# A change to a kernel

A Trainium2 kernel in raw Bass. Each change is traced through the code before it is run; then its result is given, and at the end why.

## The inputs

The reference program's inputs, by name, type and shape:

~~~text
L0_attn_u: float32 [2, 2048, 512]
L0_attn_in_proj_w: float32 [512, 2192]
L0_attn_conv_weight: float32 [4, 1024]
L0_attn_conv_bias: float32 [1024]
L0_attn_A_log: float32 [16]
L0_attn_dt_bias: float32 [16]
L0_attn_D_param: float32 [16]
L0_attn_norm_scale: float32 [1024]
L0_attn_out_proj_w: float32 [1024, 512]
L0_ffn_SU_ug: float32 [512]
L0_ffn_SU_dp: float32 [2048]
L0_ffn_Wscale_ug: float32 [4096]
L0_ffn_Wscale_dp: float32 [512]
L0_ffn_W_up: float32 [2048, 512]
L0_ffn_W_gate: float32 [2048, 512]
L0_ffn_W_down: float32 [512, 2048]
~~~

## The kernel

This version passes the check below. Parts that the changes do not touch are left out, as marked.

~~~python
import concourse.bass as bass
from concourse import mybir
from contextlib import ExitStack
F32 = mybir.dt.float32
F16 = mybir.dt.float16
BF16 = mybir.dt.bfloat16
I32 = mybir.dt.int32
AX_X = mybir.AxisListType.X
ALU = mybir.AluOpType
ACT = mybir.ActivationFunctionType
P = 128
BATCH, SEQ, DM = 2, 2048, 512
DI, NS, NH, HD, TAPS = 1024, 64, 16, 64, 4
DPROJ = 2 * DI + 2 * NS + NH
FF = 2048
TB = 256
NT = TB // P
NBLK = SEQ // TB
NBLOCKS = BATCH * NBLK
KD = DM // P
CX = DI // P
KF = FF // P
BC0 = 2 * DI
NBC = 2 * NS + NH
LN_EPS, RMS_EPS = 1e-5, 1e-6
LA_MIN = -1000.0
RSQRT_SEED = float(0x5F3759DF - (1 << 22) + (1 << 30))
PEAK = 2.0 ** 15
XN_SCALE = 2.0 ** 11
H_SCALE = PEAK / DM
Y_SCALE = PEAK / 1024
H_UNDO = 0.5 * H_SCALE / (PEAK * XN_SCALE) ** 2
WI_GROUPS = [((0, DI), 0), ((DI, DI), 2), ((BC0, 2 * NS), 4), ((BC0 + 2 * NS, NH), 5)]
TIMELINE = """
# ... lines 35 to 40 left out
F6 D4 dec03 vw01 int01 st00
F7 D5 itr01 st01 ssq0 dq10 dq11
F8 D6 dec10 z00
F9 D7 z01 dec11 vw10
F10 D8 int10 yt00 yt01
F11 D9 itr10 O0 st10 dq12 dq13
F12 D10 dec12 dec13 vw11 ln
F13 D11 int11 itr11 st11 ssq1
z10 F14 D12 z11
F15 D13 xt0 xt1 yt10 D14 yt11 D15 O1 fin
""".split()
PREPARATION = {-1: "sq0 ba0 bb0", 0: "nq0", 1: "nb0", 2: "nq1", 3: "nb1 nq2", 4: "nb2 nq3", 5: "nb3 nq4", 6: "nb4 nq5", 7: "nb5 ws wi0",
               8: "dsc0 wi1", 9: "dsc1", 10: "dsc2 wi2", 11: "dsc3", 12: "wi3", 14: "dsq0", 15: "dsq1", 16: "dsq2", 17: "dsq3",
               18: "dx0", 19: "dx1", 20: "dx2", 21: "dx3", 28: "pk",
               33: "wo0", 34: "wo1", 35: "wo2", 36: "wo3", 37: "wo4", 38: "wo5", 39: "wo6", 40: "wo7"}
RING_READER = {"bc": "dve", "xp": "act", "qk": "act", "cs": "act", "G": "dve", "vt": "act", "dec": "act",
               "int": "dve", "itr": "dve", "st": "dve", "z": "dve", "yt": "dve", "xt": "dve"}
BANKS = 4
def kind(step):
    return step.rstrip("0123456789")
def index(step):
    return [int(c) for c in step[len(kind(step)):]]
RING = [s for s in TIMELINE if kind(s) in RING_READER]
NR = len(RING)
NR_ACT = sum(RING_READER[kind(s)] == "act" for s in RING)
NR_DVE = NR - NR_ACT
def filled(step):
    return RING.index(step) + 1
def emptied(step):
    who = RING_READER[kind(step)]
    return sum(RING_READER[kind(s)] == who for s in RING[:RING.index(step) + 1])
def before(step):
    n = RING.index(step)
    if n >= BANKS:
        return RING[n - BANKS], 0
    return [s for m, s in enumerate(RING) if m % BANKS == n][-1], 1
def program(nc, u, in_w, conv_w, conv_b, a_log, dt_bias, d_param, norm_scale, out_w,
# ... lines 78 to 81 left out
    gate_v = w_gate.rearrange("(g t p) k -> g p t k", t=4, p=P)
    down_v = w_down.rearrange("(t p) k -> p t k", p=P)
    GR = FF // DM
    ctx = ExitStack()
    with ctx:
        def sem(name):
            return ctx.enter_context(nc.semaphore(name))
        def sb(name, shape, dt=F32):
            return ctx.enter_context(nc.sbuf_tensor(name, shape, dt))
        banks = [ctx.enter_context(nc.psum_tensor(f"bank{n}", [P, 512], F32)) for n in range(8)]
        wi = sb("wi", [P, KD, 2, DPROJ], F16)
        wug = sb("wug", [P, KD, 2, 2 * FF], F16)
        wd = sb("wd", [P, KF, 2, DM], F16)
        wo = sb("wo", [P, CX, 2, DM], F16)
        conv = sb("conv", [P, (TAPS + 1) * CX])
        row3 = sb("row3", [P, 3, NH])
        ident = sb("ident", [P, P])
        upto = sb("upto", [P, P])
        after = sb("after", [P, P])
        ones = sb("ones", [P, P])
        upto16 = sb("upto16", [P, P], F16)
        after16 = sb("after16", [P, P], F16)
        gate_scale = sb("gate_scale", [P, KF])
        scal = sb("scal", [P, 5])
        S_BC, S_DT, S_Z, S_Y, S_OUT = (scal[:, n:n + 1] for n in range(5))
        WS_UG, WS_DP, SU_UG, SU_DP, NORM, CONVW, CONVB = 0, 32, 36, 40, 56, 64, 96
        vec_loaded, bcast_loaded, wi_loaded, wo_loaded, wo_early = (sem(n) for n in ("vec_loaded", "bcast_loaded", "wi_loaded", "wo_loaded", "wo_early"))
        down_loaded = sem("down_loaded")
        consts_made, cols_filled, cols_ready = sem("consts_made"), sem("cols_filled"), sem("cols_ready")
        had_ready, negexp_ready = sem("had_ready"), sem("negexp_ready")
        nat_loaded, nat_squared, half_done, mixed_done, mixed_used = (sem(n) for n in ("nat_loaded", "nat_squared", "half_done", "mixed_done", "mixed_used"))
        wt_filled, wt_copied, hw_filled, hw_high, hw_stored = (sem(n) for n in ("wt_filled", "wt_copied", "hw_filled", "hw_high", "hw_stored"))
        piece_squared, piece_summed, norms_filled, norms_taken = (sem(n) for n in ("piece_squared", "piece_summed", "norms_filled", "norms_taken"))
        wi_scales, wi_high, wi_split, down_squared, down_scaled, down_mixed, down_last = (sem(n) for n in ("wi_scales", "wi_high", "wi_split", "down_squared", "down_scaled", "down_mixed", "down_last"))
        peaks_ready, peaks_turned, peaks_diag, peaks_filled, all_scales, wo_high = (sem(n) for n in ("peaks_ready", "peaks_turned", "peaks_diag", "peaks_filled", "all_scales", "wo_high"))
        prepared = sem("prepared")
        with ExitStack() as prep:
            def tmp(name, shape, dt=F32):
                return prep.enter_context(nc.sbuf_tensor(name, shape, dt))
            big = tmp("big", [P, 4 * FF])
            down_nat = big[:, :].rearrange("p (t k) -> p t k", t=4)
            pair = tmp("pair", [P, 2, 4, DM])
            wo_nat = pair[:, :, :, :].rearrange("p s t n -> p (s t) n")
            wo32 = wo[:, :, :, :].rearrange("p a s n -> p (a s n)").bitcast(F32).rearrange("p (s t n) -> p s t n", s=2, t=4)
            nat, half = pair[:, 0, :, :], pair[:, 1, :, :]
            mixed = [wo32[:, n, :, :] for n in range(2)]
            down_mix = wd[:, :, :, :].rearrange("p a s n -> p (a s n)").bitcast(F32).rearrange("p (t k) -> p t k", t=4)
            zx_nat = [[wug[:, a, s, FF:2 * FF].bitcast(F32) for s in range(2)] for a in range(KD)]
            bc_nat = tmp("bc_nat", [P, KD, NBC])
            wi_flat = wi[:, :, :, :].rearrange("p a s n -> p (a s n)")
            wo_first = wi_flat[:, 0:2 * CX * DM].bitcast(F32).rearrange("p (a n) -> p a n", a=CX)
# ... lines 133 to 141 left out
            pw = tmp("pw", [P, 32])
            nat_scale = tmp("nat_scale", [P, 36])
            gu = tmp("gu", [P, KF])
            cmax = tmp("cmax", [P, 7])
# ... lines 146 to 151 left out
            UG_UNITS = 2 * GR * KD
            UNITS = UG_UNITS + KF
            def down_stage(stage):
                return (down_nat, down_mix) if stage % 2 == 0 else (down_mix, down_nat)
            def wi_src(a, col, w):
                if col >= BC0:
                    return bc_nat[:, a, col - BC0:col - BC0 + w]
                return zx_nat[a][col // DI][:, col % DI:col % DI + w]
            NORM_BLOCKS = [[(wo_first[:, a, :], cols[:, NORM + a:NORM + a + 1]) for a in range(CX)]]
            NORM_BLOCKS += [[(wi_src(a, c, w), 1.0) for a in range(KD)]
                            for c, w in [(c, 512) for c in range(0, BC0, 512)] + [(BC0, NBC)]]
            PIECE = [sum(len(b) for b in NORM_BLOCKS[:n]) for n in range(len(NORM_BLOCKS) + 1)]
            steps = {n: [] for n in range(-1, UNITS)}
            for n, what in PREPARATION.items():
                steps[n] += what.split()
            for g in range(1, 2 * GR):
                steps[max(4 * g - 6, -1)] += [f"sq{g}", f"ba{g}"]
                steps[max(4 * g - 5, 0)] += [f"bb{g}"]
            ORDER = steps[-1] + ["T0"]
            for n in range(UNITS):
                ORDER += ([f"T{n + 1}"] if n + 1 < UNITS else []) + [f"H{n}"] + steps[n]
            def parse(step):
                k = kind(step)
                return k, int(step[len(k):] or 0)
            block = ctx.enter_context(nc.Block())
            @block.sync
            def _(sp):
                def load_group(g):
                    sp.dma_start(nat, (up_v[g] if g < GR else gate_v[g - GR])).then_inc(nat_loaded, 16)
                for at, rows, src in ((WS_UG, 32, ws_ug), (WS_DP, 4, ws_dp), (SU_UG, 4, su_ug), (SU_DP, 16, su_dp), (NORM, 8, norm_scale), (CONVB, 8, conv_b)):
                    sp.dma_start(vec[at:at + rows, :], src.rearrange("(r p) -> r p", p=P)).then_inc(vec_loaded, 16)
                sp.dma_start(vec[CONVW:CONVW + 32, :], conv_w.rearrange("j (r p) -> (j r) p", p=P)).then_inc(vec_loaded, 16)
                for n, row in enumerate((dt_bias, a_log, d_param)):
                    sp.dma_start(brow[0:1, n * NH:(n + 1) * NH], row.rearrange("(a h) -> a h", a=1)).then_inc(bcast_loaded, 16)
                sp.dma_start(wo_first, out_w.rearrange("(a p) n -> p a n", p=P)).then_inc(wo_early, 16)
                for g in range(1, 2 * GR):
                    sp.wait_ge(nat_squared, g)
                    sp.wait_ge(half_done, g)
                    load_group(g)
                    if g == 1:
                        in_v = in_w.rearrange("(a p) n -> p a n", p=P)
                        for s in range(2):
                            sp.dma_start(wug[:, :, s, FF:2 * FF].bitcast(F32), in_v[:, :, s * DI:(s + 1) * DI]).then_inc(wi_loaded, 16)
                        sp.dma_start(bc_nat[:, :, :], in_v[:, :, BC0:DPROJ]).then_inc(wi_loaded, 16)
                    if g in (2, 3):
                        t = 2 * (g - 2)
                        sp.dma_start(down_nat[:, t:t + 2, :], down_v[:, t:t + 2, :]).then_inc(down_loaded, 16)
                sp.wait_ge(nat_squared, 2 * GR)
                sp.wait_ge(mixed_done, 2 * GR)
                sp.dma_start(wo_nat, out_w.rearrange("(a p) n -> p a n", p=P)).then_inc(wo_loaded, 16)
                sp.sem_inc(prepared, 1)
            @block.gpsimd
            def _(pool):
                pool.memset(ones[:, :], 1.0)
                pool.memset(ones16[:, :], 1.0)
                pool.memset(ident[:, :], 0.0)
                pool.iota(hi0, [[0, P]], base=0, channel_multiplier=1)
                pool.iota(hi1, [[1, P]], base=0, channel_multiplier=0).then_inc(consts_made, 1)
                pool.wait_ge(consts_made, 1)
                pool.affine_select(out=ident[:, :], in_=ident[:, :], compare_op=ALU.not_equal, fill=1.0,
                                   base=0, pattern=[[-1, P]], channel_multiplier=1)
                pool.affine_select(out=upto[:, :], in_=ones[:, :], compare_op=ALU.is_ge, fill=0.0,
                                   base=0, pattern=[[1, P]], channel_multiplier=-1)
                pool.affine_select(out=after[:, :], in_=ones[:, :], compare_op=ALU.is_gt, fill=0.0,
                                   base=0, pattern=[[-1, P]], channel_multiplier=1).then_inc(consts_made, 1)
                pool.wait_ge(consts_made, 2)
                pool.tensor_copy(upto16[:, :], upto[:, :])
                pool.tensor_copy(after16[:, :], after[:, :]).then_inc(consts_made, 1)
                pool.wait_ge(down_scaled, KD - 1)
                for stage in range(4):
                    if stage:
                        pool.wait_ge(down_mixed, stage)
                    if stage == 1:
                        pool.wait_ge(down_squared, KD - 1)
                    a, b = down_stage(stage)
                    va, vb = (x[:, 0:KD - 1, :].rearrange("p t (m c w) -> p (t m) c w", c=2, w=P << stage) for x in (a, b))
                    pool.tensor_tensor(vb[:, :, 0, :], va[:, :, 0, :], va[:, :, 1, :], ALU.add)
                    pool.tensor_tensor(vb[:, :, 1, :], va[:, :, 0, :], va[:, :, 1, :], ALU.subtract).then_inc(down_mixed, 1)
                pool.sem_inc(prepared, 1)
            @block.scalar
            def _(act):
                act.dma_start(nat, up_v[0]).then_inc(nat_loaded, 16)
                act.wait_ge(cols_filled, 1)
                nc.scalar.activation(cols[:, 0:104], banks[6][:, 0:104], ACT.Copy)
                nc.scalar.activation(row3[:, 0, :], banks[6][:, 128:128 + NH], ACT.Copy)
                nc.scalar.activation(row3[:, 1, :], banks[6][:, 128 + NH:128 + 2 * NH], ACT.Exp)
                nc.scalar.activation(row3[:, 2, :], banks[6][:, 128 + 2 * NH:128 + 3 * NH], ACT.Copy).then_inc(negexp_ready, 1)
                act.wait_ge(cols_ready, 1)
                for step in ORDER:
                    k, n = parse(step)
                    if k == "sq":
                        act.drain()
                        act.wait_ge(nat_loaded, 16 * (n + 1))
                        if n >= GR:
                            act.wait_ge(norms_taken, 6)
                        for t in range(4):
                            if n < GR:
                                dump = wug[:, t, 0, n * 512:(n + 1) * 512].bitcast(BF16)
                            else:
                                dump = banks[6 + t % 2][:, :]
                                if t == 2:
                                    act.drain()
                            ins = nc.scalar.activation(dump, nat[:, t, :], ACT.Square,
                                                       scale=cols[:, 4 * n + t:4 * n + t + 1], accum_out=nsq[:, 4 * n + t:4 * n + t + 1])
                        ins.then_inc(nat_squared, 1)
                    elif k == "nq":
                        if n == 0:
                            act.wait_ge(wo_early, 16)
                        if n == 1:
                            act.wait_ge(wi_loaded, 3 * 16)
                        for m, (src, scale) in enumerate(NORM_BLOCKS[n], PIECE[n]):
                            if m >= 8:
                                act.wait_ge(piece_summed, m - 7)
                            nc.scalar.activation(square[m % 8][:, 0:src.shape[-1]], src, ACT.Square, scale=scale).then_inc(piece_squared, 1)
                    elif k == "T":
                        act.wait_ge(wt_filled, n + 1)
                        if n >= 2:
                            act.wait_ge(hw_filled, n - 1)
                        nc.scalar.activation(wt[n % 2][:, :], banks[n % 2][:, :], ACT.Copy).then_inc(wt_copied, 1)
                    elif k == "H":
                        act.wait_ge(hw_filled, n + 1)
                        g, a = divmod(n, KD)
                        if n < UG_UNITS:
                            if n == GR * KD:
                                act.wait_ge(wi_split, 1)
                            dst, sc = wug[:, a, 0, g * 512:(g + 1) * 512], cols[:, SU_UG + a:SU_UG + a + 1]
                        else:
                            a = n - UG_UNITS
                            dst, sc = wd[:, a, 0, :], down_store[:, a:a + 1]
                        nc.scalar.activation(dst, banks[2 + n % 4][:, :], ACT.Copy, scale=sc).then_inc(hw_high, 1)
                    elif k == "wi":
                        act.wait_ge(wi_scales, 1)
                        for (c, w), s in WI_GROUPS:
                            ins = nc.scalar.activation(wi[:, n, 0, c:c + w], wi_src(n, c, w), ACT.Copy, scale=glob[:, s:s + 1])
                        ins.then_inc(wi_high, 1)
                    elif k == "dsq":
                        act.drain()
                        act.wait_ge(down_scaled, n + 1)
                        act.wait_ge(wi_split, 1)
                        nc.scalar.activation(wug[:, KD - 1, 0, FF:2 * FF].bitcast(BF16), down_nat[:, n, :], ACT.Square,
                                             scale=float(FF) ** 0.5, accum_out=nsq[:, 32 + n:33 + n]).then_inc(down_squared, 1)
                    elif k == "pk":
                        act.wait_ge(all_scales, 1)
                    elif k == "wo":
                        act.wait_ge(wo_loaded, 16)
                        act.wait_ge(mixed_used, 2 * GR)
                        nc.scalar.activation(wo[:, n, 0, :], wo_nat[:, n, :], ACT.Copy, scale=wo_store[:, n:n + 1]).then_inc(wo_high, 1)
                act.drain().then_inc(prepared, 1)
            @block.vector
            def _(dve):
# ... lines 302 to 304 left out
                for s in (4, 2, 1):
                    nc.vector.tensor_scalar(hi0, hi2, s, None, ALU.logical_shift_right)
                    dve.drain()
                    nc.vector.tensor_tensor(hi2, hi0, hi2, ALU.bitwise_xor)
                    dve.drain()
                nc.vector.tensor_scalar(hi0, hi2, 1, None, ALU.bitwise_and)
                dve.drain()
                nc.vector.tensor_scalar(had[:, :], hi0, -2.0, 1.0, ALU.mult, ALU.add).then_inc(had_ready, 1)
                def power_above(sq, out):
                    s, o = sq.bitcast(I32), out.bitcast(I32)
                    nc.vector.tensor_scalar(o, s, 23, None, ALU.logical_shift_right)
                    dve.drain()
                    nc.vector.tensor_scalar(o, o, 129.0, None, ALU.add)
                    dve.drain()
                    nc.vector.tensor_scalar(o, o, 1, 23, ALU.logical_shift_right, ALU.logical_shift_left)
                    dve.drain()
                def inverse_power(x, out):
                    nc.vector.tensor_scalar(out.bitcast(I32), x.bitcast(I32), -1.0, float(254 << 23), ALU.mult, ALU.add)
                    dve.drain()
                def butterfly(src, dst, w):
                    vs = src.rearrange("p t (m c w) -> p (t m) c w", c=2, w=w)
                    vd = dst.rearrange("p t (m c w) -> p (t m) c w", c=2, w=w)
                    nc.vector.tensor_tensor(vd[:, :, 0, :], vs[:, :, 0, :], vs[:, :, 1, :], ALU.add)
                    return nc.vector.tensor_tensor(vd[:, :, 1, :], vs[:, :, 0, :], vs[:, :, 1, :], ALU.subtract)
                def peaks():
# ... lines 330 to 333 left out
                    nc.vector.reduce_max(peak[:, 1:2], nsq[:, 32:36], AX_X).then_inc(peaks_ready, 1)
                    nc.vector.tensor_scalar(gate_scale[:, :], pw[:, KF:2 * KF], 0.5 * undo, None, ALU.mult)
                    dve.wait_ge(peaks_turned, 1)
                    nc.vector.reduce_max(peak2[:, 0:1], banks[6][0:2, 0:P], AX_X)
                    dve.drain()
                    nc.vector.tensor_scalar(peak2[:, 1:3], ident[0:2, 0:2], peak2[:, 0:1], None, ALU.mult).then_inc(peaks_diag, 1)
                    dve.wait_ge(peaks_filled, 1)
                    nc.vector.tensor_copy(glob[:, 8:10], banks[7][:, 0:2])
# ... lines 342 to 346 left out
                    dve.drain()
                    nc.vector.tensor_scalar(glob[:, 10:11], glob[:, 10:11], 1.0 / (H_SCALE * PEAK), None, ALU.mult)
                    nc.vector.tensor_scalar(glob[:, 11:12], glob[:, 11:12], 1.0 / (Y_SCALE * PEAK), None, ALU.mult)
                    dve.drain()
                    nc.vector.tensor_tensor(S_OUT, glob[:, 10:11], glob[:, 11:12], ALU.max)
                    dve.drain()
                    inverse_power(S_OUT, glob[:, 12:13])
                    inverse_power(cpw[:, 0:1], glob[:, 13:14])
                    nc.vector.tensor_scalar(glob[:, 14:15], glob[:, 12:13], 1.0 / H_SCALE, None, ALU.mult)
                    nc.vector.scalar_tensor_tensor(glob[:, 15:16], cpw[:, 0:1], 1.0 / Y_SCALE, glob[:, 12:13], ALU.mult, ALU.mult)
                    nc.vector.scalar_tensor_tensor(S_Y, glob[:, 13:14], Y_SCALE, S_Z, ALU.mult, ALU.mult)
                    dve.drain()
                    nc.vector.scalar_tensor_tensor(down_store[:, :], gu[:, :], glob[:, 14:15], cols[:, SU_DP:SU_DP + KF], ALU.mult, ALU.mult)
                    nc.vector.tensor_scalar(wo_store[:, :], cols[:, NORM:NORM + CX], glob[:, 15:16], None, ALU.mult).then_inc(all_scales, 1)
                    dve.wait_ge(all_scales, 1)
                undo = 1.0 / (PEAK * XN_SCALE)
                for step in ORDER:
                    k, n = parse(step)
                    if k == "ba":
                        dve.wait_ge(nat_loaded, 16 * (n + 1))
                        butterfly(nat, half, P).then_inc(half_done, 1)
                        if n == 0:
                            dve.wait_ge(negexp_ready, 1)
                            nc.vector.tensor_scalar(row3[:, 1, :], row3[:, 1, :], -1.0, None, ALU.mult)
                            nc.vector.tensor_scalar(conv[:, :], cols[:, CONVW:CONVW + (TAPS + 1) * CX], 0.5, None, ALU.mult)
                            nc.vector.tensor_scalar(nat_scale[:, 32:36], cols[:, WS_DP:WS_DP + 4], float(FF) ** -0.5, None, ALU.mult).then_inc(cols_ready, 1)
                    elif k == "bb":
                        dve.wait_ge(nat_squared, n + 1)
                        c = slice(4 * n, 4 * n + 4)
                        power_above(nsq[:, c], pw[:, c])
                        if n >= 2:
                            dve.wait_ge(mixed_used, n - 1)
                        butterfly(half, mixed[n % 2], 2 * P)
                        inverse_power(pw[:, c], nat_scale[:, c])
                        nc.vector.scalar_tensor_tensor(nat_scale[:, c], nat_scale[:, c], PEAK * float(DM) ** -0.5, cols[:, c], ALU.mult, ALU.mult)
                        dve.drain()
                        for t in range(4):
                            ins = nc.vector.tensor_scalar(mixed[n % 2][:, t, :], mixed[n % 2][:, t, :], nat_scale[:, 4 * n + t:4 * n + t + 1], None, ALU.mult)
                        ins.then_inc(mixed_done, 1)
                    elif k == "H":
                        dve.wait_ge(hw_high, n + 1)
                        g, a = divmod(n, KD)
                        if n < UG_UNITS:
                            dst, sc = wug[:, a, :, g * 512:(g + 1) * 512], cols[:, SU_UG + a:SU_UG + a + 1]
                        else:
                            a = n - UG_UNITS
                            dst, sc = wd[:, a, :, :], down_store[:, a:a + 1]
                        nc.vector.scalar_tensor_tensor(dst[:, 1, :], banks[2 + n % 4][:, :], sc, dst[:, 0, :], ALU.mult, ALU.subtract).then_inc(hw_stored, 1)
                    elif k == "nb":
                        dve.wait_ge(norms_filled, n + 1)
                        o = banks[6 + n % 2]
                        if n == 5:
                            nc.vector.reduce_max(cmax[:, 4:5], o[:, 0:2 * NS], AX_X)
                            ins = nc.vector.reduce_max(cmax[:, 5:6], o[:, 2 * NS:NBC], AX_X)
                        else:
                            col = 6 if n == 0 else n - 1
                            ins = nc.vector.reduce_max(cmax[:, col:col + 1], o[:, :], AX_X)
                        ins.then_inc(norms_taken, 1)
                    elif k == "ws":
# ... lines 406 to 410 left out
                        inverse_power(cpw[:, 0:6], glob[:, 0:6])
                        nc.vector.tensor_scalar(glob[:, 0:6], glob[:, 0:6], PEAK, None, ALU.mult).then_inc(wi_scales, 1)
                        nc.vector.tensor_scalar(S_BC, cpw[:, 4:5], undo, None, ALU.mult)
                        nc.vector.tensor_scalar(S_DT, cpw[:, 5:6], undo, None, ALU.mult)
                        nc.vector.tensor_scalar(S_Z, cpw[:, 0:1], 0.5 * undo, None, ALU.mult)
                        nc.vector.tensor_scalar(glob[:, 6:7], cpw[:, 2:3], undo, None, ALU.mult)
                        dve.drain()
                        nc.vector.tensor_scalar(conv[:, 0:TAPS * CX], conv[:, 0:TAPS * CX], glob[:, 6:7], None, ALU.mult)
                    elif k == "wi":
                        dve.wait_ge(wi_high, n + 1)
                        for (c, w), s in WI_GROUPS:
                            ins = nc.vector.scalar_tensor_tensor(wi[:, n, 1, c:c + w], wi_src(n, c, w), glob[:, s:s + 1], wi[:, n, 0, c:c + w],
                                                                 ALU.mult, ALU.subtract)
                        if n == KD - 1:
                            ins.then_inc(wi_split, 1)
                            dve.wait_ge(wi_split, 1)
                    elif k == "dsc":
                        dve.wait_ge(down_loaded, 16 * (n // 2 + 1))
                        nc.vector.tensor_scalar(down_nat[:, n, :], down_nat[:, n, :], nat_scale[:, 32 + n:33 + n], None, ALU.mult).then_inc(down_scaled, 1)
                    elif k == "dx":
                        dve.drain()
                        if n == 1:
                            dve.wait_ge(down_squared, KD)
                        a, b = down_stage(n)
                        butterfly(a[:, KD - 1:KD, :], b[:, KD - 1:KD, :], P << n).then_inc(down_last, 1)
                    elif k == "pk":
                        peaks()
                    elif k == "wo":
                        dve.wait_ge(wo_high, n + 1)
                        nc.vector.scalar_tensor_tensor(wo[:, n, 1, :], wo_nat[:, n, :], wo_store[:, n:n + 1], wo[:, n, 0, :], ALU.mult, ALU.subtract)
                dve.drain().then_inc(prepared, 1)
            @block.tensor
            def _(pe):
# ... lines 444 to 450 left out
                for step in ORDER:
# ... lines 452 to 459 left out
                                             start=m == PIECE[n], stop=m == PIECE[n + 1] - 1).then_inc(piece_summed, 1)
                        pe.wait_ge(piece_summed, PIECE[n + 1])
                        pe.sem_inc(norms_filled, 1)
                    elif k == "T":
                        g, a = divmod(n, KD)
                        if n < UG_UNITS:
                            if a == 0:
                                pe.wait_ge(mixed_done, g + 1)
                            src = mixed[g % 2]
                        else:
                            a = n - UG_UNITS
                            pe.wait_ge(down_mixed, 4)
                            pe.wait_ge(down_last, 4)
                            src = down_nat
                        if n >= 2:
                            pe.wait_ge(wt_copied, n - 1)
                        for t in range(4):
                            ins = nc.tensor.transpose(banks[n % 2][:, t * P:(t + 1) * P], src[:, t, a * P:(a + 1) * P], ident[:, :])
                        ins.then_inc(wt_filled, 1)
                        if n < UG_UNITS and a == KD - 1:
                            pe.wait_ge(wt_filled, n + 1)
                            pe.sem_inc(mixed_used, 1)
                    elif k == "H":
                        pe.wait_ge(wt_copied, n + 1)
                        if n >= 4:
                            pe.wait_ge(hw_stored, n - 3)
                        nc.tensor.matmul(banks[2 + n % 4][:, :], had[:, :], wt[n % 2][:, :], start=True, stop=True).then_inc(hw_filled, 1)
                    elif k == "pk":
                        pe.wait_ge(peaks_ready, 1)
                        pe.wait_ge(norms_taken, 6)
# ... lines 490 to 495 left out
        rs = sb("rs", [P, 4, NT])
        xnT = sb("xnT", [P, KD, 2, TB], F16)
        xc = [sb(f"xc{n}", [P, 2, TAPS - 1 + TB]) for n in range(2)]
        halo = sb("halo", [P, CX, TAPS - 1])
# ... lines 500 to 518 left out
        M = [Mx[:, n, :, :] for n in range(2)]
# ... lines 520 to 530 left out
        acc = banks[6:8]
        ring_filled, act_emptied, dve_emptied = sem("ring_filled"), sem("act_emptied"), sem("dve_emptied")
        ug_filled, h_ready, h_used = sem("ug_filled"), sem("h_ready"), sem("h_used")
        acc_filled, acc_emptied = sem("acc_filled"), sem("acc_emptied")
        tanh_gate, tanh_conv, tanh_z = sem("tanh_gate"), sem("tanh_conv"), sem("tanh_z")
        raw_ready, exps_done, ln_done, kq_ready = sem("raw_ready"), sem("exps_done"), sem("ln_done"), sem("kq_ready")
        conv_done, vT_ready, dr_ready, M_ready = sem("conv_done"), sem("vT_ready"), sem("dr_ready"), sem("M_ready")
        state_ready, vw_ready, y_ready, ssq_ready, yg_ready = (sem(n) for n in ("state_ready", "vw_ready", "y_ready", "ssq_ready", "yg_ready"))
        xn_ready, out_ready = sem("xn_ready"), sem("out_ready")
        h_whole, h_high, xn_high, y_high = sem("h_whole"), sem("h_high"), sem("xn_high"), sem("y_high")
        x_loaded, res_loaded, out_stored = sem("x_loaded"), sem("res_loaded"), sem("out_stored")
        def position(step):
            return ring[RING.index(step) % BANKS]
        def bcast(ap, n):
            return ap.unsqueeze(len(ap.shape)).to_broadcast(list(ap.shape) + [n])
        @block.sync
        def _(sp):
            sp.wait_ge(prepared, 5)
            sp.dma_start(xin[:, :, :], x_v[0]).then_inc(x_loaded, 16)
            def step(i, following):
                sp.wait_ge(ring_filled, (i + 1) * NR + filled("vt3"))
                sp.dma_start(xin[:, :, :], x_v[following]).then_inc(x_loaded, 16)
                sp.wait_ge(ring_filled, (i + 1) * NR + filled("itr11"))
                sp.dma_start(res[:, :, :], x_v[i]).then_inc(res_loaded, 16)
                sp.wait_ge(out_ready, (i + 1) * NT)
                sp.dma_start(out_v[i], res[:, :, :]).then_inc(out_stored, 16)
            sp.sem_inc(out_stored, 16)
            with sp.Fori(0, NBLOCKS - 1) as i:
                step(i, i + 1)
            step(NBLOCKS - 1, 0)
            sp.wait_ge(x_loaded, 16 * (NBLOCKS + 1))
            sp.wait_ge(out_stored, 16 * (NBLOCKS + 1))
        @block.tensor
        def _(pe):
# ... lines 565 to 568 left out
            def bank(i, s):
                prior, ago = before(s)
                reader, count = (act_emptied, NR_ACT) if RING_READER[kind(prior)] == "act" else (dve_emptied, NR_DVE)
                pe.wait_ge(reader, (i + 1 - ago) * count + emptied(prior))
                return position(s)
            def transpose_x(i, s):
                j, = index(s)
                pe.wait_ge(xn_ready, (i + 1) * NT + j + 1)
                o = bank(i, s)
                for a in range(KD):
                    ins = nc.tensor.transpose(o[:, a * P:(a + 1) * P], xin[:, j, a * P:(a + 1) * P], ident[:, :])
                ins.then_inc(ring_filled, 1)
            def products(out, pairs, first=True, last=True):
                for n, (lhsT, rhs) in enumerate(pairs):
                    ins = nc.tensor.matmul(out, lhsT, rhs, start=first and n == 0, stop=last and n == len(pairs) - 1)
                return ins
            def three(lhsT, rhs):
                return [(lhsT(0), rhs(0)), (lhsT(0), rhs(1)), (lhsT(1), rhs(0))]
            def body(i):
                for s in TIMELINE:
                    k, at = kind(s), index(s)
                    if k == "bc":
                        pe.wait_ge(dve_emptied, i * NR_DVE + emptied("xt1"))
                        o = bank(i, s)
                        for j in range(NT):
                            ins = products(o[:, j * NBC:(j + 1) * NBC],
                                           [pq for a in range(KD) for pq in three(lambda u: xnT[:, a, u, j * P:(j + 1) * P], lambda u: wi[:, a, u, BC0:DPROJ])])
                        ins.then_inc(ring_filled, 1)
                    elif k == "xp":
                        o = bank(i, s)
                        for c in range(2):
                            col = DI + (2 * at[0] + c) * P
                            ins = products(o[:, c * TB:(c + 1) * TB],
                                           [pq for a in range(KD) for pq in three(lambda u: wi[:, a, u, col:col + P], lambda u: xnT[:, a, u, :])])
                        ins.then_inc(ring_filled, 1)
                    elif k == "F":
# ... lines 605 to 701 left out
        def _(act):
# ... lines 703 to 706 left out
            def copy_xn(i, s):
                j, = index(s)
                act.wait_ge(ring_filled, (i + 1) * NR + filled(s))
                nc.scalar.activation(xnT[:, :, 0, j * P:(j + 1) * P], position(s)[:, :].rearrange("p (a t) -> p a t", a=KD),
                                     ACT.Copy, scale=XN_SCALE).then_inc(xn_high, 1)
            def body(i):
                def ring_has(s):
                    act.wait_ge(ring_filled, (i + 1) * NR + filled(s))
                    return position(s)
                for s in TIMELINE:
                    k, at = kind(s), index(s)
                    if k == "xp":
                        o = ring_has(s)
                        act.wait_ge(conv_done, (i + 1) * 4 + at[0] - 1)
                        nc.scalar.activation(xc[at[0] % 2][:, :, TAPS - 1:],
                                             o[:, :].rearrange("p (c t) -> p c t", c=2), ACT.Copy).then_inc(act_emptied, 1)
                    elif k == "elu":
                        act.wait_ge(raw_ready, i + 2)
# ... lines 725 to 732 left out
                    elif k == "F":
# ... lines 734 to 736 left out
                        nc.scalar.activation(tg[c % 2][:, :], ug[c % 2][:, 0:TB], ACT.Tanh,
                                             scale=gate_scale[:, c:c + 1]).then_inc(tanh_gate, 1)
                        act.wait_ge(h_used, (i + 1) * KF + c - 2)
                        act.wait_ge(h_whole, (i + 1) * KF + c + 1)
                        nc.scalar.activation(h[c % 3][:, 0, :], tg[c % 2][:, :], ACT.Copy).then_inc(h_high, 1)
                    elif k == "qk":
                        o = ring_has(s)
                        nc.scalar.activation(qkT[:, :, :, :].rearrange("n a t p -> n (a t p)"), o[0:NS, :], ACT.Copy).then_inc(act_emptied, 1)
                    elif k == "cs":
                        o = ring_has(s)
# ... lines 747 to 749 left out
                    elif k == "vt":
                        o = ring_has(s)
                        nc.scalar.activation(v[:, :, 2 * at[0] * P:(2 * at[0] + 2) * P],
                                             o[:, :].rearrange("p (t c) -> p t c", t=NT), ACT.Copy).then_inc(act_emptied, 1)
                    elif k == "dec":
                        c, q = at
# ... lines 756 to 766 left out
                    elif k == "z":
                        act.drain()
                        o = ring_has(s)
                        act.wait_ge(yg_ready, (i + 1) * 4 + 2 * at[0] + at[1])
                        nc.scalar.activation(zt[:, :], o[:, :], ACT.Tanh, scale=S_Z).then_inc(tanh_z, 1)
                    elif k == "yt":
                        o = ring_has(s)
                        nc.scalar.activation(yT[:, 4 * at[1]:4 * at[1] + 4, 0, :],
                                             o[:, :].rearrange("p (a t) -> p a t", a=4), ACT.Copy).then_inc(y_high, 1)
                    elif k == "xt":
                        copy_xn(i, s)
# ... lines 778 to 818 left out
        def _(dve):
# ... lines 820 to 824 left out
            def rsqrt(xh, y, a):
                nc.vector.tensor_scalar(a.bitcast(I32), xh.bitcast(I32), 1, None, ALU.logical_shift_right)
                dve.drain()
                nc.vector.tensor_scalar(y.bitcast(I32), a.bitcast(I32), -1.0, RSQRT_SEED, ALU.mult, ALU.add)
                dve.drain()
                for _ in range(3):
                    for j in range(xh.shape[-1]):
                        c = slice(j, j + 1)
                        nc.vector.tensor_scalar(a[:, c], y[:, c], y[:, c], xh[:, c], ALU.mult, ALU.mult)
                    dve.drain()
                    nc.vector.scalar_tensor_tensor(y, a, 1.5, y, ALU.add, ALU.mult)
                    dve.drain()
# ... lines 837 to 850 left out
            def body(i):
                def ring_has(s):
                    dve.wait_ge(ring_filled, (i + 1) * NR + filled(s))
                    return position(s)
                for s in TIMELINE:
# ... lines 856 to 879 left out
                    elif k == "cv":
                        n = at[0]
                        dve.wait_ge(act_emptied, (i + 1) * NR_ACT + emptied(f"xp{n}"))
                        dve.wait_ge(ring_filled, (i + 1) * NR + (0 if n < 2 else filled(f"vt{n - 2}")))
                        x = xc[n % 2]
                        nc.vector.tensor_copy(x[:, :, 0:TAPS - 1], halo[:, 2 * n:2 * n + 2, :])
# ... lines 886 to 976 left out
            def low_xn(i, s):
                j, = index(s)
                dve.wait_ge(xn_high, (i + 1) * NT + j + 1)
                part = xnT[:, :, :, j * P:(j + 1) * P]
                nc.vector.scalar_tensor_tensor(part[:, :, 1, :], position(s)[:, :].rearrange("p (a t) -> p a t", a=KD), XN_SCALE,
                                               part[:, :, 0, :], ALU.mult, ALU.subtract).then_inc(dve_emptied, 1)
# ... lines 983 to 993 left out
_INS = ["u", "in_proj_w", "conv_weight", "conv_bias", "A_log", "dt_bias", "D_param", "norm_scale", "out_proj_w"]
_FFN = ["SU_ug", "SU_dp", "Wscale_ug", "Wscale_dp", "W_up", "W_gate", "W_down"]
def kernel(**inputs):
# ... lines 997 to 1002 left out
    for name in [f"L0_attn_{n}" for n in _INS] + [f"L0_ffn_{n}" for n in _FFN]:
        a = _np.ascontiguousarray(inputs[name])
        arrays[f"in_{name}_dram"] = a
        args.append(nc.dram_tensor(f"in_{name}_dram", a.shape, _mybir.dt.from_np(a.dtype), kind="ExternalInput").ap())
    shape = inputs["L0_attn_u"].shape
    out = nc.dram_tensor("out_0_dram", shape, _mybir.dt.float32, kind="ExternalOutput").ap()
# ... lines 1009 to 1012 left out
~~~

## The check

Each version is built for the chip and then run in the instruction-level simulator with its race detector on. The run must end, and the outputs must be finite and agree with the reference within bounds. A version can fail by a data race, a semaphore race, a deadlock, NaN or inf, wrong values, a read of memory that it has not written, or a refusal by the build. The simulator fills memory that was never written with NaN and refuses most reads of bytes that still belong to an earlier tile.

## Change 1, to the kernel above

~~~diff
--- before.py
+++ after.py
@@ -50,8 +50,8 @@
 F15 D13 xt0 xt1 yt10 D14 yt11 D15 O1 fin
 """.split()
 PREPARATION = {-1: "sq0 ba0 bb0", 0: "nq0", 1: "nb0", 2: "nq1", 3: "nb1 nq2", 4: "nb2 nq3", 5: "nb3 nq4", 6: "nb4 nq5", 7: "nb5 ws wi0",
-               8: "dsc0 wi1", 9: "dsc1", 10: "dsc2 wi2", 11: "dsc3", 12: "wi3", 14: "dsq0", 15: "dsq1", 16: "dsq2", 17: "dsq3",
-               18: "dx0", 19: "dx1", 20: "dx2", 21: "dx3", 28: "pk",
+               8: "wi1", 10: "wi2", 12: "dsc3 wi3", 15: "dsq0", 16: "dsq1", 17: "dsq2", 18: "dsq3",
+               20: "dx0", 21: "dx1", 24: "dx2", 25: "dx3", 28: "pk",
                33: "wo0", 34: "wo1", 35: "wo2", 36: "wo3", 37: "wo4", 38: "wo5", 39: "wo6", 40: "wo7"}
 RING_READER = {"bc": "dve", "xp": "act", "qk": "act", "cs": "act", "G": "dve", "vt": "act", "dec": "act",
                "int": "dve", "itr": "dve", "st": "dve", "z": "dve", "yt": "dve", "xt": "dve"}
@@ -106,10 +106,10 @@
         S_BC, S_DT, S_Z, S_Y, S_OUT = (scal[:, n:n + 1] for n in range(5))
         WS_UG, WS_DP, SU_UG, SU_DP, NORM, CONVW, CONVB = 0, 32, 36, 40, 56, 64, 96
         vec_loaded, bcast_loaded, wi_loaded, wo_loaded, wo_early = (sem(n) for n in ("vec_loaded", "bcast_loaded", "wi_loaded", "wo_loaded", "wo_early"))
-        down_loaded = sem("down_loaded")
+        down_loaded = [sem("down_loaded0"), sem("down_loaded1")]
         consts_made, cols_filled, cols_ready = sem("consts_made"), sem("cols_filled"), sem("cols_ready")
         had_ready, negexp_ready = sem("had_ready"), sem("negexp_ready")
-        nat_loaded, nat_squared, half_done, mixed_done, mixed_used = (sem(n) for n in ("nat_loaded", "nat_squared", "half_done", "mixed_done", "mixed_used"))
+        nat_loaded, nat_squared, half_done, mixed_whole, mixed_done, mixed_used = (sem(n) for n in ("nat_loaded", "nat_squared", "half_done", "mixed_whole", "mixed_done", "mixed_used"))
         wt_filled, wt_copied, hw_filled, hw_high, hw_stored = (sem(n) for n in ("wt_filled", "wt_copied", "hw_filled", "hw_high", "hw_stored"))
         piece_squared, piece_summed, norms_filled, norms_taken = (sem(n) for n in ("piece_squared", "piece_summed", "norms_filled", "norms_taken"))
         wi_scales, wi_high, wi_split, down_squared, down_scaled, down_mixed, down_last = (sem(n) for n in ("wi_scales", "wi_high", "wi_split", "down_squared", "down_scaled", "down_mixed", "down_last"))
@@ -161,12 +161,15 @@
             NORM_BLOCKS += [[(wi_src(a, c, w), 1.0) for a in range(KD)]
                             for c, w in [(c, 512) for c in range(0, BC0, 512)] + [(BC0, NBC)]]
             PIECE = [sum(len(b) for b in NORM_BLOCKS[:n]) for n in range(len(NORM_BLOCKS) + 1)]
+            ACT_SCALES = GR
             steps = {n: [] for n in range(-1, UNITS)}
             for n, what in PREPARATION.items():
                 steps[n] += what.split()
             for g in range(1, 2 * GR):
                 steps[max(4 * g - 6, -1)] += [f"sq{g}", f"ba{g}"]
                 steps[max(4 * g - 5, 0)] += [f"bb{g}"]
+                if g >= ACT_SCALES:
+                    steps[4 * g - 4] += [f"sc{g}"]
             ORDER = steps[-1] + ["T0"]
             for n in range(UNITS):
                 ORDER += ([f"T{n + 1}"] if n + 1 < UNITS else []) + [f"H{n}"] + steps[n]
@@ -195,9 +198,9 @@
                         sp.dma_start(bc_nat[:, :, :], in_v[:, :, BC0:DPROJ]).then_inc(wi_loaded, 16)
                     if g in (2, 3):
                         t = 2 * (g - 2)
-                        sp.dma_start(down_nat[:, t:t + 2, :], down_v[:, t:t + 2, :]).then_inc(down_loaded, 16)
+                        sp.dma_start(down_nat[:, t:t + 2, :], down_v[:, t:t + 2, :]).then_inc(down_loaded[g - 2], 16)
                 sp.wait_ge(nat_squared, 2 * GR)
-                sp.wait_ge(mixed_done, 2 * GR)
+                sp.wait_ge(mixed_whole, 2 * GR)
                 sp.dma_start(wo_nat, out_w.rearrange("(a p) n -> p a n", p=P)).then_inc(wo_loaded, 16)
                 sp.sem_inc(prepared, 1)
             @block.gpsimd
@@ -217,6 +220,10 @@
                 pool.wait_ge(consts_made, 2)
                 pool.tensor_copy(upto16[:, :], upto[:, :])
                 pool.tensor_copy(after16[:, :], after[:, :]).then_inc(consts_made, 1)
+                pool.wait_ge(cols_ready, 1)
+                for t in range(KD - 1):
+                    pool.wait_ge(down_loaded[t // 2], 16)
+                    pool.tensor_scalar(down_nat[:, t, :], down_nat[:, t, :], nat_scale[:, 32 + t:33 + t], None, ALU.mult).then_inc(down_scaled, 1)
                 pool.wait_ge(down_scaled, KD - 1)
                 for stage in range(4):
                     if stage:
@@ -254,6 +261,11 @@
                             ins = nc.scalar.activation(dump, nat[:, t, :], ACT.Square,
                                                        scale=cols[:, 4 * n + t:4 * n + t + 1], accum_out=nsq[:, 4 * n + t:4 * n + t + 1])
                         ins.then_inc(nat_squared, 1)
+                    elif k == "sc":
+                        act.wait_ge(mixed_whole, n + 1)
+                        for t in range(4):
+                            ins = nc.scalar.activation(mixed[n % 2][:, t, :], mixed[n % 2][:, t, :], ACT.Copy, scale=nat_scale[:, 4 * n + t:4 * n + t + 1])
+                        ins.then_inc(mixed_done, 1)
                     elif k == "nq":
                         if n == 0:
                             act.wait_ge(wo_early, 16)
@@ -286,7 +298,10 @@
                         ins.then_inc(wi_high, 1)
                     elif k == "dsq":
                         act.drain()
-                        act.wait_ge(down_scaled, n + 1)
+                        if n < KD - 1:
+                            act.wait_ge(down_scaled, n + 1)
+                        else:
+                            act.wait_ge(down_last, 1)
                         act.wait_ge(wi_split, 1)
                         nc.scalar.activation(wug[:, KD - 1, 0, FF:2 * FF].bitcast(BF16), down_nat[:, n, :], ACT.Square,
                                              scale=float(FF) ** 0.5, accum_out=nsq[:, 32 + n:33 + n]).then_inc(down_squared, 1)
@@ -379,10 +394,11 @@
                         butterfly(half, mixed[n % 2], 2 * P)
                         inverse_power(pw[:, c], nat_scale[:, c])
                         nc.vector.scalar_tensor_tensor(nat_scale[:, c], nat_scale[:, c], PEAK * float(DM) ** -0.5, cols[:, c], ALU.mult, ALU.mult)
-                        dve.drain()
-                        for t in range(4):
-                            ins = nc.vector.tensor_scalar(mixed[n % 2][:, t, :], mixed[n % 2][:, t, :], nat_scale[:, 4 * n + t:4 * n + t + 1], None, ALU.mult)
-                        ins.then_inc(mixed_done, 1)
+                        dve.drain().then_inc(mixed_whole, 1)
+                        if n < ACT_SCALES:
+                            for t in range(4):
+                                ins = nc.vector.tensor_scalar(mixed[n % 2][:, t, :], mixed[n % 2][:, t, :], nat_scale[:, 4 * n + t:4 * n + t + 1], None, ALU.mult)
+                            ins.then_inc(mixed_done, 1)
                     elif k == "H":
                         dve.wait_ge(hw_high, n + 1)
                         g, a = divmod(n, KD)
@@ -425,8 +441,8 @@
                             ins.then_inc(wi_split, 1)
                             dve.wait_ge(wi_split, 1)
                     elif k == "dsc":
-                        dve.wait_ge(down_loaded, 16 * (n // 2 + 1))
-                        nc.vector.tensor_scalar(down_nat[:, n, :], down_nat[:, n, :], nat_scale[:, 32 + n:33 + n], None, ALU.mult).then_inc(down_scaled, 1)
+                        dve.wait_ge(down_loaded[n // 2], 16)
+                        nc.vector.tensor_scalar(down_nat[:, n, :], down_nat[:, n, :], nat_scale[:, 32 + n:33 + n], None, ALU.mult).then_inc(down_last, 1)
                     elif k == "dx":
                         dve.drain()
                         if n == 1:
@@ -469,7 +485,7 @@
                         else:
                             a = n - UG_UNITS
                             pe.wait_ge(down_mixed, 4)
-                            pe.wait_ge(down_last, 4)
+                            pe.wait_ge(down_last, 5)
                             src = down_nat
                         if n >= 2:
                             pe.wait_ge(wt_copied, n - 1)
~~~

### Trace

1. Hunks in order.
 - `PREPARATION`: `dsc0..2` dropped, `dsc3` at 12, `dsq` at 15..18, `dx` at 20, 21, 24, 25.
 - Semaphores: `down_loaded` becomes a list of two; `mixed_whole` is new.
 - `ORDER`: `ACT_SCALES = GR`; `sc{g}` enters `steps[4*g-4]` for g >= 4.
 - SP: `down_loaded[g - 2]`; the wait before the `wo_nat` load moves to `mixed_whole`.
 - Pool: three in-place `tensor_scalar` on `down_nat`, incrementing `down_scaled`.
 - ACT: `sc` scales `mixed` in place; `dsq3` waits on `down_last`.
 - DVE: `bb` increments `mixed_whole` from its drain and scales only for n < 4; `dsc` increments `down_last`.
 - PE: the `down_last` wait is 5.

2. Numbers. GR = 512*4/512 = 4, KD = 4, KF = 16, UG_UNITS = 32, UNITS = 48. `sq/ba` for g = 1..7 sit at -1, 2, 6, 10, 14, 18, 22; `bb` at 0, 3, 7, 11, 15, 19, 23; `sc4..sc7` at 12, 16, 20, 24. `PREPARATION` entries come first in each list, so `steps[12]` is dsc3, wi3, sc4 and `steps[18]` is dsq3, sq6, ba6. Each unit n emits T{n+1}, H{n}, then `steps[n]`.

3. Can `sc` deadlock? sc4 needs `mixed_whole` 5, from bb4 in `steps[11]`. bb4 needs `nat_squared` 5 (sq4, step 10) and `mixed_used` 3 (T11, issued in unit 10). PE's T16 needs `mixed_done` 5 and is issued in unit 15, after sc4 at 12. For g = 7: bb7 at 23 needs `mixed_used` 6, hence T23 (unit 22); sc7 at 24; T28 in unit 27. Every wait points to something earlier in `ORDER`, so no cycle arises here.

4. Does `sc` read finished bytes? `dve.drain().then_inc(mixed_whole, 1)` follows both butterfly halves into `mixed[n % 2]` and the `scalar_tensor_tensor` that writes `nat_scale[:, c]`. The Trainium skill's PSUM page gives a drain's increment as a proper standalone barrier. ACT reads after `act.wait_ge(mixed_whole, n + 1)`; g = 7, t = 3 uses column 31, inside the 36 columns. The operands are SBUF fp32 [128, 512] with a [128, 1] scale, the form the ScalarE page allows. Each trip writes another t, so the four do not depend on each other. Their queue is strict FIFO, and the last one's increment feeds PE.

5. `mixed_done` now has two incrementers. Could ACT's fifth arrive before DVE's fourth? DVE's fourth is attached to bb3's last scaling. bb4's drain comes after that on DVE, gives `mixed_whole` 5, and sc4 waits for 5. The increments are totally ordered: 1..4 by DVE, 5..8 by ACT. PE's waits 1..8 therefore each name one state.

6. Reuse of `mixed[0]`: bb6 writes it after `mixed_used` 5, which PE gives after group 4's T19 completes (`wt_filled` 20). T16 had waited for `mixed_done` 5, so sc4's writes also precede bb6. The final reuse as `wo` waits `mixed_used` 8. The chain holds.

7. The SP wait: `wo_nat` covers `nat` and `half`. Readers of `nat` are sq7 (`nat_squared` 8) and ba7; the reader of `half` is bb7's butterfly. The eighth `mixed_whole` is a drain after both DVE reads. The scaling that remains, sc7, touches only `mixed`. The weaker wait still covers every reader.

8. Pool scaling: who writes `nat_scale[:, 32:36]`? In ba0 the instruction carrying `.then_inc(cols_ready, 1)` is that write itself, and Pool waits for it. For t = 0, 1, 2 the load waits are `down_loaded[0]`, `[0]`, `[1]` at 16, one DMA per semaphore. These are SBUF operands, so the bar on GpSimd in PSUM does not apply. `down_scaled` reaches 3, and Pool waits 3 before stage 0. The wait on `cols_ready` depends on no later Pool output, since `consts_made` is incremented before.

9. `dsq`: n = 0..2 wait `down_scaled` 1..3. For n = 3, `down_last` 1 comes from dsc3 at step 12; the next increment is dx0 at 20, on the same engine and later. Pool's stage 1 overwrites t 0..2 only after `down_squared` 3, from dsq2 at 17. dx1 at 21 overwrites t = 3 only after `down_squared` 4, from dsq3 at 18. Both orders hold.

10. Does the later dsq3 collide with an H store? Its dump is `wug[:, 3, 0, 2048:4096]`. The first H into it is n = 19 (g = 4, a = 3). dsq3 is in `steps[18]`, before H19, and sq6 after it starts with `act.drain()`, so the two ACT writes are separated. The source that the dump destroys, `zx_nat[3][0]`, is finished by `wi_split`. One slot later would have been too late; this one fits.

11. `down_last`: 1 from dsc3 plus 4 from dx0..dx3 makes 5, and T32 waits 5 in unit 31, after dx3 at 25. `dve.drain()` opens each dx, so dsc3 to dx0 and dx0 to dx1 are fenced. T32 also waits `down_mixed` 4; H32 overwrites `wd` only after that. `pk` at 28 follows dx1, which has seen `down_squared` 4.

12. Pool's stage 0 now starts earlier. Formerly dsc2 at step 10 gated its write of `down_mix` (the bytes of `wd`), after the norm sums at 0..7. Now it may start once the g = 3 load lands, around step 2. Is anything of the norm phase kept in `wd`? `wo_first` is in `wi`, `zx_nat` in `wug`, `bc_nat` is its own tile. The definition of `square` is among lines 133 to 141, left out. The large printed tiles (wi 35072, wug 65536, wd 32768, wo 16384, big 32768, pair 16384) already take 198912 bytes, so `square` may well alias something. `wi_flat` has 9344 free fp16 elements past `wo_first`, room for eight fp32 rows of 512. No printed line puts it in `wd`, so this stays an unseen risk.

13. Removed lines: `dsc0..2` gave DVE the old `down_scaled` increments, and all three printed readers of that semaphore are adjusted: Pool's 3, dsq's 1..3, dsq3's replacement. Both printed uses of `down_loaded` index the list. The two further semaphores are small against the 256 on the core, of which some are reserved.

14. Weighing: no printed access is unordered, no count is off, and no cycle shows. The riskiest printed access is ACT's in-place scaling of `mixed`, closed by `act.wait_ge(mixed_whole, n + 1)` before it and `mixed_done` to PE after it. A tight second is dsq3's dump, closed by sq6's drain before H19. The leftover doubt is the unseen alias of step 12, which would be a data race. The forecast is a pass.

Verdict before the run: it passes the check (chance of passing: 82 in 100).

### Result

The version passed the check.

## Why change 1 passed

A near version failed with a semaphore race:

~~~text
SemaphoreRace: Pool (I-111) waits for semaphore $105 down_loaded >= 16, which can be met by SP (I-72) (incremented it to 16) and also by SP (I-76) (incremented it to 32): on hardware the wait may pass after either.
~~~

From that version to this one:

~~~diff
--- before.py
+++ after.py
@@ -51,5 +51,5 @@
 """.split()
 PREPARATION = {-1: "sq0 ba0 bb0", 0: "nq0", 1: "nb0", 2: "nq1", 3: "nb1 nq2", 4: "nb2 nq3", 5: "nb3 nq4", 6: "nb4 nq5", 7: "nb5 ws wi0",
-               8: "wi1", 10: "wi2", 12: "dsc3 wi3", 16: "dsq0", 17: "dsq1", 18: "dsq2", 19: "dsq3",
+               8: "wi1", 10: "wi2", 12: "dsc3 wi3", 15: "dsq0", 16: "dsq1", 17: "dsq2", 18: "dsq3",
                20: "dx0", 21: "dx1", 24: "dx2", 25: "dx3", 28: "pk",
                33: "wo0", 34: "wo1", 35: "wo2", 36: "wo3", 37: "wo4", 38: "wo5", 39: "wo6", 40: "wo7"}
@@ -107,5 +107,5 @@
         WS_UG, WS_DP, SU_UG, SU_DP, NORM, CONVW, CONVB = 0, 32, 36, 40, 56, 64, 96
         vec_loaded, bcast_loaded, wi_loaded, wo_loaded, wo_early = (sem(n) for n in ("vec_loaded", "bcast_loaded", "wi_loaded", "wo_loaded", "wo_early"))
-        down_loaded = sem("down_loaded")
+        down_loaded = [sem("down_loaded0"), sem("down_loaded1")]
         consts_made, cols_filled, cols_ready = sem("consts_made"), sem("cols_filled"), sem("cols_ready")
         had_ready, negexp_ready = sem("had_ready"), sem("negexp_ready")
@@ -199,5 +199,5 @@
                     if g in (2, 3):
                         t = 2 * (g - 2)
-                        sp.dma_start(down_nat[:, t:t + 2, :], down_v[:, t:t + 2, :]).then_inc(down_loaded, 16)
+                        sp.dma_start(down_nat[:, t:t + 2, :], down_v[:, t:t + 2, :]).then_inc(down_loaded[g - 2], 16)
                 sp.wait_ge(nat_squared, 2 * GR)
                 sp.wait_ge(mixed_whole, 2 * GR)
@@ -223,5 +223,5 @@
                 pool.wait_ge(cols_ready, 1)
                 for t in range(KD - 1):
-                    pool.wait_ge(down_loaded, 16 * (t // 2 + 1))
+                    pool.wait_ge(down_loaded[t // 2], 16)
                     pool.tensor_scalar(down_nat[:, t, :], down_nat[:, t, :], nat_scale[:, 32 + t:33 + t], None, ALU.mult).then_inc(down_scaled, 1)
                 pool.wait_ge(down_scaled, KD - 1)
@@ -442,5 +442,5 @@
                             dve.wait_ge(wi_split, 1)
                     elif k == "dsc":
-                        dve.wait_ge(down_loaded, 16 * (n // 2 + 1))
+                        dve.wait_ge(down_loaded[n // 2], 16)
                         nc.vector.tensor_scalar(down_nat[:, n, :], down_nat[:, n, :], nat_scale[:, 32 + n:33 + n], None, ALU.mult).then_inc(down_last, 1)
                     elif k == "dx":
~~~

Pool now scales the first three parts of `down_nat` in place, so a Pool wait must tell exactly which load has landed. The place that could most easily break is the load count. SP issues two loads, at g = 2 and g = 3.

In the near version both incremented one `down_loaded`, and Pool's first wait was `pool.wait_ge(down_loaded, 16 * (t // 2 + 1))`, which is 16 for t = 0. The message says that this wait "can be met by SP (I-72) (incremented it to 16) and also by SP (I-76) (incremented it to 32)". No printed wait makes the second load depend on Pool having passed 16, or on the first load having landed.

The rule comes from the message, and the Trainium skill's DMA page gives the chip's reason: a DMA's 16 is up to sixteen separate completions, so two in flight on one semaphore can fill the count before the first has landed.

In this version `.then_inc(down_loaded[g - 2], 16)` gives each load its own semaphore, and `pool.wait_ge(down_loaded[t // 2], 16)` can be met by one DMA only. The other line that differs moves `dsq0`..`dsq3` one step earlier, which puts `dsq3`'s dump before H19's store; the message does not report that fault. The base kernel also shared the semaphore, but its DVE reached `dsc0` only in `steps[8]`; `ba3`, in `steps[6]`, came earlier and `dsc0` itself followed `bb0`..`bb3`. `ba3`'s wait on `nat_loaded` is likely what protected it; the exact ordering accepted is not shown.

The trace in hindsight. The forecast was right. Step 8 decided it: "one DMA per semaphore". It did not spell out why a shared count fails.

Step 10: "the first H into it is n = 19 (g = 4, a = 3)" is right. `divmod(19, 4)` is (4, 3), and g = 4 writes columns 2048 to 2559. Recounting the tiles of step 12: wi 4*2*2192*2 = 35072, wug 65536, wd 32768, wo 16384, big 32768, pair 16384, sum 198912; 17536 - 8192 = 9344 free elements in `wi_flat`. These numbers hold. Step 13 is false in two details: three printed lines index `down_loaded` (SP's increment and the waits of Pool and DVE), not two, and Pool's wait for 3 on `down_scaled` is unchanged by the diff, not adjusted.

Step 12 rested on left-out lines for `square`; the pass settles that doubt for the simulator, not for the chip.

To carry over. When a consumer of several DMA loads moves to another engine, check that each load which a wait on a shared load semaphore does not count is ordered after that wait or after the loads it counts, or that the new engine's earlier waits already cover the loads it counts, or that each load has its own semaphore.
